# A change to a kernel

A Trainium2 kernel in raw Bass. Each change is traced through the code before it is run; then its result is given, and at the end why.

## The inputs

From the reference program:

~~~python
kernel_name = 'mk_xattn_ffn_d1_seqx_r8_371e19'
~~~

The reference program's inputs, by name, type and shape:

~~~text
x: float32 [32, 64, 128]
ctx_1024: float32 [32, 64, 128]
L0_xattn_Wq: float32 [128, 128]
L0_xattn_bq: float32 [128]
L0_xattn_Wk: float32 [128, 128]
L0_xattn_bk: float32 [128]
L0_xattn_Wv: float32 [128, 128]
L0_xattn_bv: float32 [128]
L0_ffn_gate_w: float32 [128, 8]
L0_ffn_gate_b: float32 [8]
L0_ffn_w1: float32 [8, 128, 1024]
L0_ffn_b1: float32 [8, 1024]
L0_ffn_w2: float32 [8, 512, 128]
L0_ffn_b2: float32 [8, 128]
~~~

## The kernel

This version passes the check below. Parts that the changes do not touch are left out, as marked.

~~~python
from contextlib import ExitStack
import numpy as np
import concourse.bass as bass
from concourse import mybir
F32 = mybir.dt.float32
F32R = mybir.dt.float32r
BF16 = mybir.dt.bfloat16
I32 = mybir.dt.int32
ALU = mybir.AluOpType
ACT = mybir.ActivationFunctionType
AX = mybir.AxisListType.X
P = 128
BATCH, SEQ, D = 32, 64, 128
TOK = BATCH * SEQ
NT = TOK // P
G = NT // 2
SLOTS = SEQ // 2
E = 8
FF = 512
FC = FF // P
CH = 2
XT = 256
MAX_TILES = (CH * TOK - E) // XT + E
HALVES = XT // P
AHEAD = 3
NCOL = HALVES * (MAX_TILES + AHEAD)
HOT_STARTS = (0, NT // 2, NT, CH * NT - NT // 2, CH * NT - NT // 4)
HOT_PARTS = tuple(zip(HOT_STARTS, HOT_STARTS[1:] + (CH * NT,)))
QUAD = D // 4
NEG = -3.0e38
LN_EPS = 1e-5
LOGISTIC_R, LOGISTIC_N = 3.9, 10
_W = [("ident", 128), ("fwd", 2 * 128), ("alt", 2 * 2), ("wave", 1), ("dc", 128), ("pick", 3),
      ("inv", 2 * 3 * 128), ("tri", 128), ("ones", 128), ("iota", 128), ("pcol", 1), ("choice", CH * NT),
      ("rev", E), ("steps", E), ("reset", E * NT), ("dummy", NCOL)]
COL, _at = {}, 0
# ... lines 37 to 39 left out
NCONST = _at
NFIRST = COL["inv"][0]
FROM_RE = {(0, 0, 0): (0, 1), (0, 0, 1): (2, 1), (1, 0, 0): (2, -1), (1, 0, 1): (0, 1),
           (0, 1, 0): (1, 1), (0, 1, 1): (3, 1), (1, 1, 0): (3, 1), (1, 1, 1): (1, -1)}
FROM_IM = {(0, 0, 0): (1, -1), (0, 0, 1): (3, -1), (1, 0, 0): (3, -1), (1, 0, 1): (1, 1),
           (0, 1, 0): (0, 1), (0, 1, 1): (2, 1), (1, 1, 0): (2, -1), (1, 1, 1): (0, 1)}
def constants():
# ... lines 47 to 51 left out
    def put(name, v):
        c[:, COL[name][0]:COL[name][1]] = np.asarray(v, np.float64).reshape(P, -1)
    s, k = np.arange(SEQ), np.arange(SLOTS)
    ang = 2 * np.pi * np.outer(s, k) / SEQ
    fwd = np.zeros((P, 2, 2, SLOTS))
# ... lines 57 to 60 left out
    alt = np.zeros((P, 2))
# ... lines 62 to 78 left out
    wave = np.sin(alpha * lam) * np.cos(-2.0 * lam + beta * lam ** 2)
    put("wave", np.tile(1.0 + 0.1 * wave, 2))
# ... lines 81 to 83 left out
    put("iota", np.tile(np.arange(P), (P, 1)))
    put("pcol", np.arange(P))
    put("choice", np.tile(1 + np.arange(CH * NT), (P, 1)))
    put("rev", np.tile(E - np.arange(E), (P, 1)))
    put("steps", np.tile(XT * np.arange(E), (P, 1)))
    reset = np.ones((P, E, NT))
    reset[:, :, 0] = 0
    put("reset", reset)
    put("dummy", P + CH * TOK + P * np.arange(NCOL)[None, :] + np.arange(P)[:, None])
    put("dc", np.tile(SEQ * (np.arange(P) % SLOTS == 0), (P, 1)))
    put("pick", np.eye(P)[:, :3])
    nyq = np.zeros((BATCH, NT, P))
    for b in range(BATCH):
        nyq[b, b // 2, (b % 2) * SEQ:(b % 2 + 1) * SEQ] = (-1.0) ** s * cubed[SLOTS].real / SEQ
    return c.astype(np.float32), nyq.reshape(BATCH, -1).astype(np.float32), float(mem_scale)
class Steps:
    def __init__(self, eng, sem):
        self.eng, self.sem, self.n, self.base = eng, sem, 0, 0
    def done(self, ins):
        ins.then_inc(self.sem, 1)
        self.n += 1
    def settle(self):
        self.eng.wait_ge(self.sem, self.base + self.n)
    def enter(self, at, per_body):
        self.start, self.per_body = self.n, per_body
        self.base, self.n = self.start + at * per_body, 0
    def leave(self, times):
        assert self.n == self.per_body, (self.n, self.per_body)
        self.base, self.n = 0, self.start + times * self.per_body
def build(nc, x, ctx_in, wq, bq, wk, bk, wv, bv, gate_w, gate_b, w1, b1, w2, b2, cst, nyq, out, mem_scale):
    xn_dram = nc.dram_tensor("xn_rows", [TOK, D], F32, kind="Internal").ap()
    y_rows = CH * TOK + P * NCOL
    y_dram = nc.dram_tensor("y_rows", [y_rows, D], F32, kind="Internal").ap()
    tiles = lambda ap: ap.rearrange("(t p) d -> p t d", p=P)
    x_t, ctx_t, out_t, xn_t = tiles(x), tiles(ctx_in), tiles(out), tiles(xn_dram)
    with ExitStack() as ctx:
        def sb(name, shape, dt=F32):
            return ctx.enter_context(nc.sbuf_tensor(name, shape, dt))
        def sem(name):
            return ctx.enter_context(nc.semaphore(name))
        const = sb("const", [P, NCONST])
        shared_a = sb("shared_a", [P, NT * P])
        nyq_inv = shared_a
# ... lines 127 to 129 left out
        x1_sb = sb("x1_sb", [P, NT, D])
        w_raw = sb("w_raw", [P, 3, D])
        basis = sb("basis", [P, 3, 2, 2 * D])
        bias3 = sb("bias3", [3, 3, D])
        shared_b = sb("shared_b", [P, CH * NT * NCOL])
        bsplit = shared_b[0:3, 0:4 * 3 * D].rearrange("p (n d) -> p n d", n=4)
        bhalf = sb("bhalf", [3, 3, 3 * D], BF16)
        bbasis = sb("bbasis", [P, 3, 2 * D], BF16)
        dc3 = sb("dc3", [P, P], BF16)
        gw_sb = sb("gw_sb", [P, E])
        gb_sb = sb("gb_sb", [P, 1, E])
        w1_hi = sb("w1_hi", [P, E, 2 * FF], F32R)
        w1_lo = sb("w1_lo", [P, E, 2 * FF], F32R)
        w1_spare = sb("w1_spare", [P, 2, 2 * FF])
        w2_sb = sb("w2_sb", [P, E * FC, D])
        w1_raw = [x1_sb[:].rearrange("p (e t) d -> p e (t d)", e=2), w1_spare[:],
                  w2_sb[:].rearrange("p (e n) d -> p e (n d)", e=4)]
        b1_rows = sb("b1_rows", [E * 2 * FC, P])
        b2_sb = sb("b2_sb", [P, E, D])
        b1_col = sb("b1_col", [P, E * 2 * FC])
        stats = sb("stats", [P, NT, 6])
        tok = sb("tok", [P, 16, NT])
# ... lines 152 to 165 left out
        sums_n = sb("sums_n", [P, 2, 64])
# ... lines 167 to 176 left out
        tri_b = sb("tri_b", [P, P], BF16)
        ones_b = sb("ones_b", [P, P], BF16)
# ... lines 179 to 182 left out
        iota_b = sb("iota_b", [P, P], BF16)
        choice_b = sb("choice_b", [P, CH * NT], BF16)
# ... lines 185 to 199 left out
        bank = ctx.enter_context(nc.psum_tensor("bank", [P, 8, 512], F32))
        def C(name, rows=P):
            return const[0:rows, COL[name][0]:COL[name][1]]
        def sums_from(m2, s):
            n0 = m2[:, 0].rearrange("p q (c d) -> p q c d", d=QUAD)
            n1 = m2[:, 1].rearrange("p q (c d) -> p q c d", d=QUAD)
            add = s.rearrange("p (q r d) -> p q r d", q=2, d=QUAD)[:, :, 0:5:4]
            sub = s[:, 3 * QUAD:9 * QUAD].rearrange("p (q r d) -> p q r d", q=2, d=QUAD)[:, :, 0:3:2]
            return (add, n0[:, :, ::-1], n1), (sub, n0[:, ::-1, ::-1], n1[:, ::-1])
        const_in, rest_in, ctx_in_s, w_in, small_in = (sem(n) for n in ("const_in", "rest_in", "ctx_in", "w_in", "small_in"))
        x_in = [sem(f"x_in{c}") for c in range(2)]
        bias_in, b1_in, w1_hi_ready, w1_ready = (sem(n) for n in ("bias_in", "b1_in", "w1_hi_ready", "w1_ready"))
        w1_in = [sem(f"w1_in{i}") for i in range(3)]
        w2_in, nyq_in, padded = sem("w2_in"), sem("nyq_in"), sem("padded")
        w_turned, basis_ready, parts_ready, bias_ready, b1_turned, b1_ready = (
            sem(n) for n in ("w_turned", "basis_ready", "parts_ready", "bias_ready", "b1_turned", "b1_ready"))
# ... lines 216 to 221 left out
        dft_done, spec_ready, proj_done, prod1_ready, half1_ready, prod2_ready, half2_ready, sums_ready, att_done, x1_ready = (
            sem(n) for n in ("dft_done", "spec_ready", "proj_done", "prod1_ready", "half1_ready", "prod2_ready",
                             "half2_ready", "sums_ready", "att_done", "x1_ready"))
# ... lines 225 to 239 left out
        def _(sp):
            for c in range(2):
                sp.dma_start(x_sb[:, 8 * c:8 * c + 8, :], x_t[:, 8 * c:8 * c + 8, :]).then_inc(x_in[c], 16)
            sp.dma_start(ctx_sb[:], ctx_t).then_inc(ctx_in_s, 16)
            sp.dma_start(const[:, NFIRST:], cst[:, NFIRST:]).then_inc(rest_in, 16)
            sp.wait_ge(padded, 4)
            sp.dma_start(nyq_inv[0:BATCH, :], nyq).then_inc(nyq_in, 16)
            sp.wait_ge(small_in, 48)
            for i, (first, end) in enumerate(((0, 2), (2, 4), (4, E))):
                sp.dma_start(w1_raw[i], w1[first:end].rearrange("e d h -> d e h")).then_inc(w1_in[i], 16)
            for c in range(4):
                sp.wait_ge(xn_ready, 4 * (c + 1))
                sp.dma_start(xn_t[:, 4 * c:4 * c + 4, :], q_sb[:, 4 * c:4 * c + 4, :]).then_inc(xn_out, 16)
            sp.wait_ge(w1_ready, E)
            sp.dma_start(w2_sb[:], w2.rearrange("e (c f) d -> f (e c) d", f=P)).then_inc(w2_in, 16)
            sp.wait_ge(bounds_ready, 1)
            last = sp.value_load(bounds[0:1, E - 1:E], min_val=E, max_val=MAX_TILES)
            for h in range(HALVES):
                sp.wait_ge(scattered[0][h], ((last + 1) // 2) * 16 + 16)
                sp.wait_ge(scattered[1][h], (last // 2) * 16 + 32)
            sp.wait_ge(xn_out, 64)
            y_back = y_dram[0:CH * TOK].rearrange("(c t p) d -> p c t d", p=P, c=CH)
            for c in range(4):
                for j in range(CH):
                    sp.dma_start(y_in[:, j, 4 * c:4 * c + 4, :], y_back[:, j, 4 * c:4 * c + 4, :]).then_inc(y_in_s[c], 16)
            for c in range(4):
                sp.wait_ge(res_ready, c + 1)
                sp.dma_start(out_t[:, 4 * c:4 * c + 4, :], res[:, 4 * c:4 * c + 4, :]).then_inc(out_done, 16)
            sp.wait_ge(out_done, 64)
        @block.scalar
        def _(a):
            a.dma_start(const[:, 0:NFIRST], cst[:, 0:NFIRST]).then_inc(const_in, 16)
            for i, b in enumerate((bq, bk, bv)):
                a.dma_start(bias3[:, i, :], b.partition_broadcast(3)).then_inc(bias_in, 16)
            for i, w in enumerate((wq, wk, wv)):
                a.dma_start(w_raw[:, i, :], w).then_inc(w_in, 16)
            a.dma_start(b1_rows[:], b1.rearrange("e (c f) -> (e c) f", f=P)).then_inc(b1_in, 16)
            a.dma_start(b2_sb[:].rearrange("p e d -> p (e d)"),
                        b2.rearrange("e d -> (e d)").partition_broadcast(P)).then_inc(small_in, 16)
            a.dma_start(gw_sb[:], gate_w).then_inc(small_in, 16)
            a.dma_start(gb_sb[:, 0, :], gate_b.partition_broadcast(P)).then_inc(small_in, 16)
            a.wait_ge(var_ready, 1)
            nc.scalar.activation(tok[:, 3, :], tok[:, 2, :], ACT.Sqrt).then_inc(sd_ready, 1)
            nc.scalar.activation(tok[:, 6, :], tok[:, 1, :], ACT.Sqrt, scale=float(D)).then_inc(sd_ready, 1)
            nc.scalar.activation(taken_a[:], tok[0:1, 2, 0:1], ACT.Exp)
            a.wait_ge(norm_ready, 1)
# ... lines 286 to 288 left out
            def to_basis(m, table):
                for (r, ri, c), (part, sign) in table.items():
                    at = r * 128 + ri * 64 + c * QUAD
                    nc.scalar.activation(basis[:, :, m, at:at + QUAD], turned[:, :, part * QUAD:(part + 1) * QUAD],
                                         ACT.Copy, scale=float(sign)).then_inc(basis_ready, 1)
            to_basis(0, FROM_RE)
            to_basis(1, FROM_IM)
            def high_parts(i):
                a.wait_ge(w1_in[i], 16)
                for j in range(2):
                    nc.scalar.activation(w1_hi[:, 2 * i + j, :], w1_raw[i][:, j, :], ACT.Copy).then_inc(w1_hi_ready, 1)
            high_parts(0)
            a.wait_ge(scale_ready, 1)
            def normalise(tiles):
                for t in tiles:
                    nc.scalar.activation(q_sb[:, t, :], x_sb[:, t, :], ACT.Identity,
                                         bias=tok[:, 10, t:t + 1], scale=tok[:, 9, t:t + 1]).then_inc(q_ready, 1)
            def keep_spectra(g, par):
                a.wait_ge(dft_done, g + 1)
                nc.scalar.activation(spec[:, par].rearrange("p s r n -> p (s r n)"), bank[:, par, :],
                                     ACT.Copy).then_inc(spec_ready, 1)
            def keep_q(g, par):
                a.wait_ge(proj_done, g + 1)
                nc.scalar.activation(q_basis[:, par, :], bank[:, 2 + par, 0:256], ACT.Copy).then_inc(q_basis_ready, 1)
            normalise(range(0, 4))
            keep_spectra(0, 0)
            normalise(range(4, 8))
            keep_spectra(1, 1)
            keep_q(0, 0)
            normalise(range(8, 12))
            keep_q(1, 1)
            normalise(range(12, NT))
            keep_spectra(2, 0)
            a.wait_ge(nyq_dft, 1)
            nc.scalar.activation(spec_n[:], bank[:, 7, 0:2 * BATCH], ACT.Copy).then_inc(nyq_spec, 1)
            a.wait_ge(nyq_proj, 1)
            nc.scalar.activation(q_n[:], bank[0:BATCH, 6, 0:128], ACT.Copy).then_inc(nyq_q, 1)
            high_parts(1)
            a.wait_ge(w1_in[2], 16)
            with a.Fori(1, G // 2 - 1) as i:
                for par in range(2):
                    keep_q(2 * i + par, par)
                    keep_spectra(2 * i + par + 1, 1 - par)
                    nc.scalar.activation(w1_hi[:, bass.ds(2 * i + par + 2, 1), :], w1_raw[2][:, bass.ds(2 * i + par - 2, 1), :],
                                         ACT.Copy).then_inc(w1_hi_ready, 1)
            keep_q(G - 2, 0)
            keep_spectra(G - 1, 1)
            keep_q(G - 1, 1)
            def keep_xnT(b):
                a.wait_ge(xn_turned, b + 1)
                nc.scalar.activation(xnT[:, 4 * b:4 * b + 4, :].rearrange("p t n -> p (t n)"), bank[:, b, :],
                                     ACT.Copy).then_inc(xnT_first, 1)
# ... lines 341 to 359 left out
            def keep_xT_hi(n):
                a.wait_ge(xT_turned, n + 1)
                nc.scalar.activation(xT_hi[:], bank[:, 4, 0:XT], ACT.Copy).then_inc(xT_hi_ready, 1)
# ... lines 363 to 380 left out
        def _(v):
            st = Steps(v, v_step)
            def op(fn, *args, **kw):
                if st.n:
                    st.settle()
                st.done(fn(*args, **kw))
            tt, ts, stt, cp = nc.vector.tensor_tensor, nc.vector.tensor_scalar, nc.vector.scalar_tensor_tensor, nc.vector.tensor_copy
            def ln_moments(part):
                me, mo, ve, vo = (stats[:, part, j] for j in (1, 4, 2, 5))
                st.done(tt(tok[:, 0, part], me, mo, ALU.add))
                st.done(tt(tok[:, 1, part], me, mo, ALU.subtract))
                st.done(tt(tok[:, 2, part], ve, vo, ALU.add))
                st.settle()
                st.done(ts(tok[:, 0, part], tok[:, 0, part], 0.5, None, ALU.mult))
                st.done(tt(tok[:, 1, part], tok[:, 1, part], tok[:, 1, part], ALU.mult))
                op(stt, tok[:, 1, part], tok[:, 1, part], D / 4.0, tok[:, 2, part], ALU.mult, ALU.add)
                st.settle()
                st.done(ts(tok[:, 2, part], tok[:, 1, part], 1.0 / D, LN_EPS, ALU.mult, ALU.add))
                return ts(tok[:, 1, part], tok[:, 1, part], 1.0 / D, None, ALU.mult)
            def ln_rstd(part):
                st.done(nc.vector.reciprocal(tok[:, 4, part], tok[:, 3, part]))
                op(tt, tok[:, 5, part], tok[:, 4, part], tok[:, 4, part], ALU.mult)
                op(tt, tok[:, 5, part], tok[:, 5, part], tok[:, 2, part], ALU.mult)
                op(ts, tok[:, 5, part], tok[:, 5, part], -0.5, 1.5, ALU.mult, ALU.add)
                op(tt, tok[:, 4, part], tok[:, 4, part], tok[:, 5, part], ALU.mult)
            every = slice(0, NT)
            for pad in (dc3[:], bbasis[:].rearrange("p s d -> p (s d)"), nyq_inv[:],
                        sums_n[:].rearrange("p q n -> p (q n)")):
                nc.vector.memset(pad, 0.0).then_inc(padded, 1)
            v.wait_ge(padded, 4)
            for c in range(2):
                v.wait_ge(x_in[c], 16)
                for t in range(8 * c, 8 * c + 8):
                    st.done(nc.vector.bn_stats(stats[:, t, :], x_sb[:, t, :]))
            st.settle()
            ln_moments(every).then_inc(var_ready, 1)
            v.wait_ge(var_ready, 1)
            v.wait_ge(sd_ready, 2)
            ln_rstd(every)
            st.settle()
            tt(tok[:, 5, :], tok[:, 4, :], tok[:, 6, :], ALU.mult).then_inc(norm_ready, 1)
            v.wait_ge(exp_ready, 1)
            op(ts, tok[:, 8, :], tok[:, 7, :], 1.0, None, ALU.add)
            op(nc.vector.reciprocal, tok[:, 8, :], tok[:, 8, :])
            for _ in range(LOGISTIC_N):
                op(ts, tok[:, 7, :], tok[:, 8, :], -1.0, 1.0, ALU.mult, ALU.add)
                op(stt, tok[:, 8, :], tok[:, 8, :], LOGISTIC_R, tok[:, 7, :], ALU.mult, ALU.mult)
            op(ts, tok[:, 8, :], tok[:, 8, :], 0.1, 0.95, ALU.mult, ALU.add)
            v.wait_ge(const_in, 16)
            op(stt, tok[:, 9, :], tok[:, 8, :], C("wave"), tok[:, 4, :], ALU.mult, ALU.mult)
            st.settle()
            stt(tok[:, 10, :], tok[:, 9, :], -1.0, tok[:, 0, :], ALU.mult, ALU.mult).then_inc(scale_ready, 1)
            st.done(cp(dc3[0:3, :], C("dc", 3)))
            v.wait_ge(parts_ready, 1)
            parts = bsplit[:, 2, :].rearrange("p (s d) -> p s d", s=3)
            for (r, ri, c), (part, sign) in FROM_RE.items():
                at = r * 128 + ri * 64 + c * QUAD
                ts(bbasis[0:3, :, at:at + QUAD], parts[:, :, part * QUAD:(part + 1) * QUAD], float(sign), None,
                   ALU.mult).then_inc(bias_ready, 1)
            v.wait_ge(b1_turned, 1)
            cp(b1_col[:], bank[:, 5, 0:E * 2 * FC]).then_inc(b1_ready, 1)
            v.wait_ge(rest_in, 16)
            st.done(cp(tri_b[:], C("tri")))
            st.done(cp(ones_b[:], C("ones")))
            st.done(cp(iota_b[:], C("iota")))
            st.done(cp(choice_b[:], C("choice")))
            def multiply(left, right, prod, rows=P):
                n = prod.shape[1]
                for j in range(2):
                    l = left[:, :, j * QUAD:(j + 1) * QUAD].unsqueeze(2).to_broadcast([rows, n, 4, QUAD])
                    r = right[:, 128 * j:128 * j + 128].rearrange("p (m c) -> p m c", c=QUAD).unsqueeze(
                        1).to_broadcast([rows, n, 4, QUAD])
                    o = prod[:, :, 128 * j:128 * j + 128].rearrange("p n (m c) -> p n m c", c=QUAD)
                    last = tt(o, l, r, ALU.mult)
                return last
            def combine(half, dst):
                h = half[:].rearrange("p (i q) n -> p i q n", i=2)
                st.done(tt(dst[:, :, 0, :], h[:, :, 0, 0:64], h[:, :, 1, 64:128], ALU.subtract))
                st.done(tt(dst[:, :, 1, :], h[:, :, 0, 64:128], h[:, :, 1, 0:64], ALU.add))
            def residual(g, par):
                v.wait_ge(att_done, g + 1)
                pair = bass.ds(2 * g, 2)
                tt(x1_sb[:, pair, :], x_sb[:, pair, :], bank[:, 6 + par, 0:256].rearrange("p (t d) -> p t d", t=2),
                   ALU.add).then_inc(x1_ready, 1)
            def residual_stats(g):
                v.wait_ge(x1_ready, g + 1)
                for j in range(2):
                    st.done(nc.vector.bn_stats(stats[:, bass.ds(2 * g + j, 1), :], x1_sb[:, bass.ds(2 * g + j, 1), :]))
            def finish(g, par):
                v.wait_ge(half2_ready, g + 1)
                combine(half2, mat2)
            def finish_sums(g, par):
                (o, n0, n1), (o2, m0, m1) = sums_from(mat2, sums[:, par])
                tt(o, n0, n1, ALU.add)
                tt(o2, m0, m1, ALU.subtract).then_inc(sums_ready, 1)
            def stage(g, par, residuals, has_before=True, beside=None):
                qk = bank[:, 2 + par, :].rearrange("p (s n) -> p s n", s=2)
                left = q_basis[:, par, :].rearrange("p (n d) -> p n d", n=4)
                v.wait_ge(q_basis_ready, g + 1)
                multiply(left, qk[:, 1, :], prod1).then_inc(prod1_ready, 1)
                if has_before:
                    finish(g - 1, 1 - par)
                for r, p in residuals:
                    residual(r, p)
                if has_before:
                    st.settle()
                    finish_sums(g - 1, 1 - par)
                if beside:
                    beside()
                v.wait_ge(half1_ready, g + 1)
                combine(half1, mat)
                for r, p in residuals:
                    residual_stats(r)
                st.settle()
                multiply(mat[:].rearrange("p i q d -> p (i q) d"), bank[:, 4 + par, 0:256], prod2).then_inc(prod2_ready, 1)
            STAGE_STEPS = 2 + 2 + 2
            stage(0, 0, [], has_before=False)
            stage(1, 1, [])
            def combine_n(dst):
                st.done(tt(half_n[:], prod_n[:, :, 0:128], prod_n[:, :, 128:256], ALU.add))
                st.settle()
                tt(dst[:, 0, :], half_n[:, 0, 0:64], half_n[:, 1, 64:128], ALU.subtract).then_inc(nyq_sums, 1)
                tt(dst[:, 1, :], half_n[:, 0, 64:128], half_n[:, 1, 0:64], ALU.add).then_inc(nyq_sums, 1)
# ... lines 504 to 507 left out
            def nyquist_v():
                v.wait_ge(nyq_sums, 2)
                st.done(multiply(mat_n, bank[0:BATCH, 7, 128:384], prod_n, BATCH))
            stage(2, 0, [], beside=nyquist_v)
            st.settle()
            combine_n(sums_n[0:BATCH])
            v.wait_ge(w1_ready, 2)
            stage(3, 1, [(0, 0), (1, 1)])
            with v.Fori(2, G // 2) as i:
                st.enter(i - 2, 2 * STAGE_STEPS)
                for par in range(2):
                    g = 2 * i + par
                    stage(g, par, [(g - 2, par)])
                st.leave(G // 2 - 2)
            first = slice(0, NT - 4)
            rest = slice(NT - 4, NT)
            st.settle()
            ln_moments(first).then_inc(var2_ready, 1)
            finish(G - 1, 1)
            st.settle()
            finish_sums(G - 1, 1)
            def scale2(part, n):
                v.wait_ge(var2_ready, n)
                v.wait_ge(sd2_ready, n)
                ln_rstd(part)
                st.settle()
                stt(tok[:, 10, part], tok[:, 4, part], -1.0, tok[:, 0, part], ALU.mult, ALU.mult).then_inc(scale2_ready, 1)
# ... lines 535 to 542 left out
            def keep_xnT(b):
                v.wait_ge(xn_turned, b + 1)
                cp(xnT[:, 4 * b:4 * b + 4, :].rearrange("p t n -> p (t n)"), bank[:, b, :]).then_inc(xnT_ready, 1)
            keep_xnT(2)
            HALF = NT // 2
# ... lines 548 to 550 left out
            def choose(part, src, best, onehot):
                op(nc.vector.tensor_reduce, best, src, AX, ALU.max)
                op(tt, rt[:, 0, part], src, wide(best), ALU.is_equal)
                op(tt, rt[:, 1, part], rt[:, 0, part], rev, ALU.mult)
                op(nc.vector.tensor_reduce, tok[:, 14, part], rt[:, 1, part], AX, ALU.max)
                op(tt, onehot, rev, wide(tok[:, 14, part]), ALU.is_equal)
# ... lines 557 to 579 left out
            op(nc.vector.tensor_tensor_scan, ex[:, 2, :], C("ones")[:, 0:E], ex[:, 1, :], 0.0, ALU.mult, ALU.add)
# ... lines 581 to 625 left out
            def keep_xT(n):
                v.wait_ge(xT_hi_ready, n + 1)
                tt(xT_lo[:], bank[:, 4, 0:XT], xT_hi[:].bitcast(F32), ALU.subtract).then_inc(xT_ready, 1)
            def move_x(n):
                cp(x_now[:], xg[:, bass.ds(n % 2, 1)].rearrange("p o h d -> p (o h) d")).then_inc(x_moved, 1)
# ... lines 631 to 668 left out
        def _(p):
            st = Steps(p, p_step)
            tt = nc.gpsimd.tensor_tensor
            p.wait_ge(bias_in, 48)
            p.wait_ge(const_in, 16)
            flat = bias3[:, :, :].rearrange("p s d -> p (s d)")
            copy = nc.gpsimd.tensor_copy
            pick = lambda i: C("pick", 3)[:, i:i + 1].to_broadcast([3, 3 * D])
            def chain(fn, *args):
                if st.n:
                    st.settle()
                st.done(fn(*args))
            chain(copy, bhalf[:, 0, :], flat)
            chain(tt, bsplit[:, 0, :], flat, bhalf[:, 0, :], ALU.subtract)
            chain(copy, bhalf[:, 1, :], bsplit[:, 0, :])
            chain(tt, bsplit[:, 1, :], bsplit[:, 0, :], bhalf[:, 1, :], ALU.subtract)
            chain(tt, bsplit[:, 0, :], bhalf[:, 0, :], pick(0), ALU.mult)
            chain(tt, bsplit[:, 2, :], bhalf[:, 1, :], pick(1), ALU.mult)
            chain(tt, bsplit[:, 3, :], bsplit[:, 1, :], pick(2), ALU.mult)
            chain(tt, bsplit[:, 0, :], bsplit[:, 0, :], bsplit[:, 2, :], ALU.add)
            st.settle()
            tt(bsplit[:, 2, :], bsplit[:, 0, :], bsplit[:, 3, :], ALU.add).then_inc(parts_ready, 1)
            def low_parts(experts):
                for e in experts:
                    i = min(e // 2, 2)
                    p.wait_ge(w1_in[i], 16)
                    p.wait_ge(w1_hi_ready, e + 1)
                    tt(w1_lo[:, e, :], w1_raw[i][:, e - 2 * i, :], w1_hi[:, e, :].bitcast(F32), ALU.subtract).then_inc(w1_ready, 1)
            low_parts(range(2))
            def add_halves(g):
                p.wait_ge(prod1_ready, g + 1)
                tt(half1[:], prod1[:, :, 0:128], prod1[:, :, 128:256], ALU.add).then_inc(half1_ready, 1)
                p.wait_ge(prod2_ready, g + 1)
                tt(half2[:], prod2[:, :, 0:128], prod2[:, :, 128:256], ALU.add).then_inc(half2_ready, 1)
            add_halves(0)
            add_halves(1)
            with p.Fori(2, G) as g:
                add_halves(g)
            low_parts(range(2, E))
            for n, (par, h) in enumerate((par, h) for par, h in ((0, 0), (0, 1), (1, 0), (1, 1), (1, 0), (1, 1))):
                at = CH * TOK + P * HALVES * MAX_TILES + 32 * n
                p.dma_start(y_dram[at:at + 32], const[0:32, 0:D]).then_inc(scattered[par][h], 16)
            for j in range(CH):
                n = slice(j * NT, (j + 1) * NT)
# ... lines 713 to 718 left out
            def take_waits(cell):
                tt(taken[:, cell:cell + 1], C("pcol", 1), C("pcol", 1), ALU.add)
            def gather(par, offsets):
                for h in range(HALVES):
                    nc.gpsimd.indirect_dma_start(
                        out=xg[:, par, h, :], out_offset=None, in_=xn_dram,
                        in_offset=bass.IndirectOffsetOnAxis(ap=offsets[:, h:h + 1], axis=0)).then_inc(gathered[par][h], 16)
            def take_lists(t, par, pair):
                p.wait_ge(x_moved, t + 2)
                for h in range(HALVES):
                    p.wait_ge(scattered[par][h], 16 * pair + 16 * (1 + par))
                nc.gpsimd.tensor_copy(lists_now[:, par], lists_all[:, bass.ds(t + AHEAD, 1)].rearrange(
                    "p o k h -> p (o k) h")).then_inc(lists_taken, 1)
                p.wait_ge(lists_taken, t + 1)
            def scatter(t, par):
                p.wait_ge(y_ready, t + 2)
                take_waits(1)
                for h in range(HALVES):
                    nc.gpsimd.indirect_dma_start(
                        out=y_dram, out_offset=bass.IndirectOffsetOnAxis(ap=lists_now[:, par, 1, h:h + 1], axis=0),
                        in_=y_sb[:, par, h, :], in_offset=None).then_inc(scattered[par][h], 16)
# ... lines 740 to 756 left out
        def _(pe):
            pe.sem_inc(act_ready, FC)
            pe.sem_inc(down_done, 1)
            pe.sem_inc(y_ready, 1)
            mm, tr = nc.tensor.matmul, nc.tensor.transpose
            ident = C("ident")
            pe.wait_ge(const_in, 16)
            pe.wait_ge(w_in, 48)
            for i in range(3):
                last = tr(bank[:, 6, i * D:(i + 1) * D], w_raw[:, i, :], ident)
            last.then_inc(w_turned, 1)
            pe.wait_ge(b1_in, 16)
            tr(bank[:, 5, 0:E * 2 * FC], b1_rows[:], ident[0:E * 2 * FC, 0:E * 2 * FC]).then_inc(b1_turned, 1)
            def nyquist(s, src, tiles):
                for t in tiles:
                    if s == 0:
                        pe.wait_ge(q_ready, t + 1)
                    last = mm(bank[:, 7, s * BATCH + 2 * t:s * BATCH + 2 * t + 2], src[:, t, :],
                              C("alt")[:, 2 * s:2 * s + 2], start=True, stop=True, skip_group_check=True)
                return last
            pe.wait_ge(ctx_in_s, 16)
            nyquist(1, ctx_sb, range(NT))
            def dft(g):
                if g >= 2:
                    pe.wait_ge(spec_ready, g - 1)
                y = bank[:, g % 2, :].rearrange("p (s r n) -> p s r n", s=2, r=2)
                for s, src in ((1, ctx_sb), (0, q_sb)):
                    if s == 0:
                        pe.wait_ge(q_ready, 2 * g + 2)
                    for j in range(2):
                        last = mm(y[:, s, :, 64 * j:64 * j + 64], src[:, 2 * g + j, :],
                                  C("fwd")[:, 128 * s:128 * s + 128].rearrange("p (r n) -> p r n", r=2), start=True, stop=True)
                last.then_inc(dft_done, 1)
            def project(g):
                if g >= 2:
                    pe.wait_ge(prod2_ready, g - 1)
                pe.wait_ge(spec_ready, g + 1)
                par = g % 2
                mm(bank[:, 2 + par, :], dc3[:], bbasis[:, 0:2, :].rearrange("p s d -> p (s d)"), start=True, stop=False,
                   skip_group_check=True)
                mm(bank[:, 4 + par, 0:256], dc3[:], bbasis[:, 2, :], start=True, stop=False, skip_group_check=True)
                for i in range(3):
                    dst = bank[:, 2 + par, 256 * i:256 * i + 256] if i < 2 else bank[:, 4 + par, 0:256]
                    src = spec[:, par, min(i, 1)]
                    mm(dst, src[:, 0], basis[:, i, 0, :], start=False, stop=False, skip_group_check=True)
                    last = mm(dst, src[:, 1], basis[:, i, 1, :], start=False, stop=True, skip_group_check=True)
                last.then_inc(proj_done, 1)
# ... lines 804 to 818 left out
            dft(0)
            nyquist(0, q_sb, range(0, 4))
            pe.wait_ge(basis_ready, 16)
            pe.wait_ge(bias_ready, 8)
            project(0)
            dft(1)
            nyquist(0, q_sb, range(4, 8))
            pe.wait_ge(b1_ready, 1)
            project(1)
            dft(2)
# ... lines 829 to 850 left out
            def turn_xn(tiles):
                for t in tiles:
                    pe.wait_ge(xn_ready, t + 1)
                    last = tr(bank[:, t // 4, (t % 4) * P:(t % 4 + 1) * P], q_sb[:, t, :], ident)
                    if t % 4 == 3:
                        last.then_inc(xn_turned, 1)
            def gate(tiles):
                for t in tiles:
                    if t < NT // 2:
                        pe.wait_ge(xnT_first, t // 4 + 1)
                    else:
                        pe.wait_ge(xnT_ready, t // 4 - 1)
                    mm(bank[:, 4 + t // (NT // 2), t * E:(t + 1) * E], xnT[:, t, :], gw_sb[:], start=True, stop=True).then_inc(gate_done, 1)
# ... lines 864 to 883 left out
            def turn_x():
                for h in range(HALVES):
                    last = tr(bank[:, 4, h * P:(h + 1) * P], x_now[:, h, :], ident)
                last.then_inc(xT_turned, 1)
            def keep_warm(times):
                for _ in range(times):
                    mm(bank[:, 0, 0:256], ident, C("fwd"), start=True, stop=True)
            keep_warm(8)
            pe.wait_ge(x_moved, 1)
            turn_x()
            keep_warm(2)
            pe.wait_ge(w1_ready, E)
            pe.wait_ge(w2_in, 16)
            for e in range(E):
# ... lines 898 to 917 left out
_INS = ["x", "ctx_1024", "L0_xattn_Wq", "L0_xattn_bq", "L0_xattn_Wk", "L0_xattn_bk", "L0_xattn_Wv", "L0_xattn_bv",
        "L0_ffn_gate_w", "L0_ffn_gate_b", "L0_ffn_w1", "L0_ffn_b1", "L0_ffn_w2", "L0_ffn_b2"]
def kernel(**inputs):
# ... lines 921 to 924 left out
    for name in _INS:
# ... lines 926 to 929 left out
        args.append(nc.dram_tensor(f"in_{name}", arr.shape, mybir.dt.from_np(arr.dtype), kind="ExternalInput").ap())
    cst, nyq, mem_scale = constants()
    for name, arr in (("const_table", cst), ("const_nyquist", nyq)):
        arrays[name] = arr
        args.append(nc.dram_tensor(name, arr.shape, F32, kind="ExternalInput").ap())
    out = nc.dram_tensor("out_0", (TOK, D), F32, kind="ExternalOutput").ap()
# ... lines 936 to 939 left out
~~~

## The check

Each version is built for the chip and then run in the instruction-level simulator with its race detector on. The run must end, and the outputs must be finite and agree with the reference within bounds. A version can fail by a data race, a semaphore race, a deadlock, NaN or inf, wrong values, a read of memory that it has not written, or a refusal by the build. The simulator fills memory that was never written with NaN and refuses most reads of bytes that still belong to an earlier tile. The race detector takes semaphore waits and drains, with what follows from them, as order. Queue order serves between TensorE's matmuls and transposes, except in the row-tile case below; on another engine it does not order a compute instruction's write after an earlier compute instruction's read, whatever the distance. It also counts as data races, when nothing orders them, two engines on one PSUM bank and 32-partition quadrant, reads included; two matmuls from different row tiles of one tiling mode into one bank and quadrant; and two Pool instructions in which different Q7 cores both read or both write the same 16 partitions, the cores being counted from each operand's start partition. A wait on an engine's compute instruction covers its earlier compute instructions. Most reads of SBUF or PSUM bytes last written under another tensor's name are refused, padding included.

## Change 1, to the kernel above

~~~diff
--- before.py
+++ after.py
@@ -30,7 +30,7 @@
 NEG = -3.0e38
 LN_EPS = 1e-5
 LOGISTIC_R, LOGISTIC_N = 3.9, 10
-_W = [("ident", 128), ("fwd", 2 * 128), ("alt", 2 * 2), ("wave", 1), ("dc", 128), ("pick", 3),
+_W = [("ident", 128), ("fwd", 2 * 128), ("alt", 2 * 2), ("wave", 1), ("dc", 3 * 128),
       ("inv", 2 * 3 * 128), ("tri", 128), ("ones", 128), ("iota", 128), ("pcol", 1), ("choice", CH * NT),
       ("rev", E), ("steps", E), ("reset", E * NT), ("dummy", NCOL)]
 COL, _at = {}, 0
@@ -90,8 +90,11 @@
     reset[:, :, 0] = 0
     put("reset", reset)
     put("dummy", P + CH * TOK + P * np.arange(NCOL)[None, :] + np.arange(P)[:, None])
-    put("dc", np.tile(SEQ * (np.arange(P) % SLOTS == 0), (P, 1)))
-    put("pick", np.eye(P)[:, :3])
+    dc = np.zeros((P, 3, P))
+    for part in range(3):
+        for i in range(3):
+            dc[3 * part + i, i] = SEQ * (np.arange(P) % SLOTS == 0)
+    put("dc", dc)
     nyq = np.zeros((BATCH, NT, P))
     for b in range(BATCH):
         nyq[b, b // 2, (b % 2) * SEQ:(b % 2 + 1) * SEQ] = (-1.0) ** s * cubed[SLOTS].real / SEQ
@@ -130,20 +133,22 @@
         x1_sb = sb("x1_sb", [P, NT, D])
         w_raw = sb("w_raw", [P, 3, D])
         basis = sb("basis", [P, 3, 2, 2 * D])
-        bias3 = sb("bias3", [3, 3, D])
+        bias_col = sb("bias_col", [P, 3])
+        bias_part = sb("bias_part", [P, 9], BF16)
+        bias_rest = sb("bias_rest", [P, 3])
+        ident_b = sb("ident_b", [P, P], BF16)
+        warm = sb("warm", [P, 2 * D], BF16)
         shared_b = sb("shared_b", [P, CH * NT * NCOL])
-        bsplit = shared_b[0:3, 0:4 * 3 * D].rearrange("p (n d) -> p n d", n=4)
-        bhalf = sb("bhalf", [3, 3, 3 * D], BF16)
-        bbasis = sb("bbasis", [P, 3, 2 * D], BF16)
-        dc3 = sb("dc3", [P, P], BF16)
+        bbasis = sb("bbasis", [P, 2 * D], BF16)
+        dc9 = sb("dc9", [P, 3, P], BF16)
         gw_sb = sb("gw_sb", [P, E])
         gb_sb = sb("gb_sb", [P, 1, E])
         w1_hi = sb("w1_hi", [P, E, 2 * FF], F32R)
         w1_lo = sb("w1_lo", [P, E, 2 * FF], F32R)
         w1_spare = sb("w1_spare", [P, 2, 2 * FF])
         w2_sb = sb("w2_sb", [P, E * FC, D])
-        w1_raw = [x1_sb[:].rearrange("p (e t) d -> p e (t d)", e=2), w1_spare[:],
-                  w2_sb[:].rearrange("p (e n) d -> p e (n d)", e=4)]
+        w1_late = w2_sb[:].rearrange("p (e n) d -> p e (n d)", e=4)
+        w1_pair = [x1_sb[:].rearrange("p (e t) d -> p e (t d)", e=2), w1_spare[:], w1_late[:, 0:2], w1_late[:, 2:4]]
         b1_rows = sb("b1_rows", [E * 2 * FC, P])
         b2_sb = sb("b2_sb", [P, E, D])
         b1_col = sb("b1_col", [P, E * 2 * FC])
@@ -209,7 +214,8 @@
         const_in, rest_in, ctx_in_s, w_in, small_in = (sem(n) for n in ("const_in", "rest_in", "ctx_in", "w_in", "small_in"))
         x_in = [sem(f"x_in{c}") for c in range(2)]
         bias_in, b1_in, w1_hi_ready, w1_ready = (sem(n) for n in ("bias_in", "b1_in", "w1_hi_ready", "w1_ready"))
-        w1_in = [sem(f"w1_in{i}") for i in range(3)]
+        w1_in = [sem(f"w1_in{i}") for i in range(4)]
+        ident_ready, bias_split, warm_ready, w1_first_hi = (sem(n) for n in ("ident_ready", "bias_split", "warm_ready", "w1_first_hi"))
         w2_in, nyq_in, padded = sem("w2_in"), sem("nyq_in"), sem("padded")
         w_turned, basis_ready, parts_ready, bias_ready, b1_turned, b1_ready = (
             sem(n) for n in ("w_turned", "basis_ready", "parts_ready", "bias_ready", "b1_turned", "b1_ready"))
@@ -241,12 +247,14 @@
             for c in range(2):
                 sp.dma_start(x_sb[:, 8 * c:8 * c + 8, :], x_t[:, 8 * c:8 * c + 8, :]).then_inc(x_in[c], 16)
             sp.dma_start(ctx_sb[:], ctx_t).then_inc(ctx_in_s, 16)
+            sp.dma_start(w1_pair[0], w1[0:2].rearrange("e d h -> d e h")).then_inc(w1_in[0], 16)
             sp.dma_start(const[:, NFIRST:], cst[:, NFIRST:]).then_inc(rest_in, 16)
-            sp.wait_ge(padded, 4)
+            sp.wait_ge(padded, 3)
             sp.dma_start(nyq_inv[0:BATCH, :], nyq).then_inc(nyq_in, 16)
-            sp.wait_ge(small_in, 48)
-            for i, (first, end) in enumerate(((0, 2), (2, 4), (4, E))):
-                sp.dma_start(w1_raw[i], w1[first:end].rearrange("e d h -> d e h")).then_inc(w1_in[i], 16)
+            for i in range(1, 4):
+                sp.dma_start(w1_pair[i], w1[2 * i:2 * i + 2].rearrange("e d h -> d e h")).then_inc(w1_in[i], 16)
+            sp.dma_start(b2_sb[:].rearrange("p e d -> p (e d)"),
+                         b2.rearrange("e d -> (e d)").partition_broadcast(P)).then_inc(small_in, 16)
             for c in range(4):
                 sp.wait_ge(xn_ready, 4 * (c + 1))
                 sp.dma_start(xn_t[:, 4 * c:4 * c + 4, :], q_sb[:, 4 * c:4 * c + 4, :]).then_inc(xn_out, 16)
@@ -269,13 +277,11 @@
         @block.scalar
         def _(a):
             a.dma_start(const[:, 0:NFIRST], cst[:, 0:NFIRST]).then_inc(const_in, 16)
-            for i, b in enumerate((bq, bk, bv)):
-                a.dma_start(bias3[:, i, :], b.partition_broadcast(3)).then_inc(bias_in, 16)
             for i, w in enumerate((wq, wk, wv)):
                 a.dma_start(w_raw[:, i, :], w).then_inc(w_in, 16)
+            for i, b in enumerate((bq, bk, bv)):
+                a.dma_start(bias_col[:, i:i + 1], b.unsqueeze(1)).then_inc(bias_in, 16)
             a.dma_start(b1_rows[:], b1.rearrange("e (c f) -> (e c) f", f=P)).then_inc(b1_in, 16)
-            a.dma_start(b2_sb[:].rearrange("p e d -> p (e d)"),
-                        b2.rearrange("e d -> (e d)").partition_broadcast(P)).then_inc(small_in, 16)
             a.dma_start(gw_sb[:], gate_w).then_inc(small_in, 16)
             a.dma_start(gb_sb[:, 0, :], gate_b.partition_broadcast(P)).then_inc(small_in, 16)
             a.wait_ge(var_ready, 1)
@@ -293,11 +299,10 @@
                                          ACT.Copy, scale=float(sign)).then_inc(basis_ready, 1)
             to_basis(0, FROM_RE)
             to_basis(1, FROM_IM)
-            def high_parts(i):
-                a.wait_ge(w1_in[i], 16)
-                for j in range(2):
-                    nc.scalar.activation(w1_hi[:, 2 * i + j, :], w1_raw[i][:, j, :], ACT.Copy).then_inc(w1_hi_ready, 1)
-            high_parts(0)
+            def high_part(e):
+                if e % 2 == 0:
+                    a.wait_ge(w1_in[e // 2], 16)
+                nc.scalar.activation(w1_hi[:, e, :], w1_pair[e // 2][:, e % 2, :], ACT.Copy).then_inc(w1_hi_ready, 1)
             a.wait_ge(scale_ready, 1)
             def normalise(tiles):
                 for t in tiles:
@@ -313,8 +318,8 @@
             normalise(range(0, 4))
             keep_spectra(0, 0)
             normalise(range(4, 8))
+            keep_q(0, 0)
             keep_spectra(1, 1)
-            keep_q(0, 0)
             normalise(range(8, 12))
             keep_q(1, 1)
             normalise(range(12, NT))
@@ -323,14 +328,12 @@
             nc.scalar.activation(spec_n[:], bank[:, 7, 0:2 * BATCH], ACT.Copy).then_inc(nyq_spec, 1)
             a.wait_ge(nyq_proj, 1)
             nc.scalar.activation(q_n[:], bank[0:BATCH, 6, 0:128], ACT.Copy).then_inc(nyq_q, 1)
-            high_parts(1)
-            a.wait_ge(w1_in[2], 16)
-            with a.Fori(1, G // 2 - 1) as i:
-                for par in range(2):
-                    keep_q(2 * i + par, par)
-                    keep_spectra(2 * i + par + 1, 1 - par)
-                    nc.scalar.activation(w1_hi[:, bass.ds(2 * i + par + 2, 1), :], w1_raw[2][:, bass.ds(2 * i + par - 2, 1), :],
-                                         ACT.Copy).then_inc(w1_hi_ready, 1)
+            for e in range(2, 4):
+                high_part(e)
+            for g in range(2, G - 2):
+                keep_q(g, g % 2)
+                keep_spectra(g + 1, 1 - g % 2)
+                high_part(g + 2)
             keep_q(G - 2, 0)
             keep_spectra(G - 1, 1)
             keep_q(G - 1, 1)
@@ -404,16 +407,19 @@
                 op(ts, tok[:, 5, part], tok[:, 5, part], -0.5, 1.5, ALU.mult, ALU.add)
                 op(tt, tok[:, 4, part], tok[:, 4, part], tok[:, 5, part], ALU.mult)
             every = slice(0, NT)
-            for pad in (dc3[:], bbasis[:].rearrange("p s d -> p (s d)"), nyq_inv[:],
-                        sums_n[:].rearrange("p q n -> p (q n)")):
+            nc.vector.memset(warm[:], 0.0).then_inc(warm_ready, 1)
+            for pad in (bbasis[:], nyq_inv[:], sums_n[:].rearrange("p q n -> p (q n)")):
                 nc.vector.memset(pad, 0.0).then_inc(padded, 1)
-            v.wait_ge(padded, 4)
+            v.wait_ge(padded, 3)
             for c in range(2):
                 v.wait_ge(x_in[c], 16)
                 for t in range(8 * c, 8 * c + 8):
                     st.done(nc.vector.bn_stats(stats[:, t, :], x_sb[:, t, :]))
             st.settle()
             ln_moments(every).then_inc(var_ready, 1)
+            v.wait_ge(const_in, 16)
+            cp(ident_b[:], C("ident")).then_inc(ident_ready, 1)
+            cp(dc9[:].rearrange("p i n -> p (i n)"), C("dc")).then_inc(bias_ready, 1)
             v.wait_ge(var_ready, 1)
             v.wait_ge(sd_ready, 2)
             ln_rstd(every)
@@ -422,28 +428,33 @@
             v.wait_ge(exp_ready, 1)
             op(ts, tok[:, 8, :], tok[:, 7, :], 1.0, None, ALU.add)
             op(nc.vector.reciprocal, tok[:, 8, :], tok[:, 8, :])
-            for _ in range(LOGISTIC_N):
-                op(ts, tok[:, 7, :], tok[:, 8, :], -1.0, 1.0, ALU.mult, ALU.add)
-                op(stt, tok[:, 8, :], tok[:, 8, :], LOGISTIC_R, tok[:, 7, :], ALU.mult, ALU.mult)
-            op(ts, tok[:, 8, :], tok[:, 8, :], 0.1, 0.95, ALU.mult, ALU.add)
-            v.wait_ge(const_in, 16)
+            op(ts, tok[:, 7, :], tok[:, 8, :], -1.0, 1.0, ALU.mult, ALU.add)
+            op(stt, tok[:, 8, :], tok[:, 8, :], -LOGISTIC_R * LOGISTIC_R, tok[:, 7, :], ALU.mult, ALU.mult)
+            for _ in range(LOGISTIC_N - 1):
+                op(stt, tok[:, 8, :], tok[:, 8, :], LOGISTIC_R, tok[:, 8, :], ALU.add, ALU.mult)
+            op(ts, tok[:, 8, :], tok[:, 8, :], -0.1 / LOGISTIC_R, 0.95, ALU.mult, ALU.add)
             op(stt, tok[:, 9, :], tok[:, 8, :], C("wave"), tok[:, 4, :], ALU.mult, ALU.mult)
             st.settle()
             stt(tok[:, 10, :], tok[:, 9, :], -1.0, tok[:, 0, :], ALU.mult, ALU.mult).then_inc(scale_ready, 1)
-            st.done(cp(dc3[0:3, :], C("dc", 3)))
             v.wait_ge(parts_ready, 1)
-            parts = bsplit[:, 2, :].rearrange("p (s d) -> p s d", s=3)
+            parts = bank[0:9, 5, 128:256]
             for (r, ri, c), (part, sign) in FROM_RE.items():
                 at = r * 128 + ri * 64 + c * QUAD
-                ts(bbasis[0:3, :, at:at + QUAD], parts[:, :, part * QUAD:(part + 1) * QUAD], float(sign), None,
+                ts(bbasis[0:9, at:at + QUAD], parts[:, part * QUAD:(part + 1) * QUAD], float(sign), None,
                    ALU.mult).then_inc(bias_ready, 1)
             v.wait_ge(b1_turned, 1)
-            cp(b1_col[:], bank[:, 5, 0:E * 2 * FC]).then_inc(b1_ready, 1)
-            v.wait_ge(rest_in, 16)
-            st.done(cp(tri_b[:], C("tri")))
-            st.done(cp(ones_b[:], C("ones")))
-            st.done(cp(iota_b[:], C("iota")))
-            st.done(cp(choice_b[:], C("choice")))
+            cp(b1_col[:], bank[:, 3, 0:E * 2 * FC]).then_inc(b1_ready, 1)
+            def low_part(e):
+                if e < 2:
+                    v.wait_ge(w1_first_hi, e + 1)
+                else:
+                    v.wait_ge(w1_hi_ready, e - 1)
+                tt(w1_lo[:, e, :], w1_pair[e // 2][:, e % 2, :], w1_hi[:, e, :].bitcast(F32), ALU.subtract).then_inc(w1_ready, 1)
+            v.wait_ge(w1_in[0], 16)
+            for e in range(2):
+                cp(w1_hi[:, e, :], w1_pair[0][:, e, :]).then_inc(w1_first_hi, 1)
+            for e in range(2):
+                low_part(e)
             def multiply(left, right, prod, rows=P):
                 n = prod.shape[1]
                 for j in range(2):
@@ -512,13 +523,17 @@
             st.settle()
             combine_n(sums_n[0:BATCH])
             v.wait_ge(w1_ready, 2)
+            low_part(2)
             stage(3, 1, [(0, 0), (1, 1)])
-            with v.Fori(2, G // 2) as i:
-                st.enter(i - 2, 2 * STAGE_STEPS)
-                for par in range(2):
-                    g = 2 * i + par
-                    stage(g, par, [(g - 2, par)])
-                st.leave(G // 2 - 2)
+            low_part(3)
+            v.wait_ge(rest_in, 16)
+            st.done(cp(tri_b[:], C("tri")))
+            st.done(cp(ones_b[:], C("ones")))
+            st.done(cp(iota_b[:], C("iota")))
+            st.done(cp(choice_b[:], C("choice")))
+            for g in range(4, G):
+                stage(g, g % 2, [(g - 2, g % 2)])
+                low_part(g)
             first = slice(0, NT - 4)
             rest = slice(NT - 4, NT)
             st.settle()
@@ -670,31 +685,16 @@
             st = Steps(p, p_step)
             tt = nc.gpsimd.tensor_tensor
             p.wait_ge(bias_in, 48)
-            p.wait_ge(const_in, 16)
-            flat = bias3[:, :, :].rearrange("p s d -> p (s d)")
             copy = nc.gpsimd.tensor_copy
-            pick = lambda i: C("pick", 3)[:, i:i + 1].to_broadcast([3, 3 * D])
             def chain(fn, *args):
                 if st.n:
                     st.settle()
                 st.done(fn(*args))
-            chain(copy, bhalf[:, 0, :], flat)
-            chain(tt, bsplit[:, 0, :], flat, bhalf[:, 0, :], ALU.subtract)
-            chain(copy, bhalf[:, 1, :], bsplit[:, 0, :])
-            chain(tt, bsplit[:, 1, :], bsplit[:, 0, :], bhalf[:, 1, :], ALU.subtract)
-            chain(tt, bsplit[:, 0, :], bhalf[:, 0, :], pick(0), ALU.mult)
-            chain(tt, bsplit[:, 2, :], bhalf[:, 1, :], pick(1), ALU.mult)
-            chain(tt, bsplit[:, 3, :], bsplit[:, 1, :], pick(2), ALU.mult)
-            chain(tt, bsplit[:, 0, :], bsplit[:, 0, :], bsplit[:, 2, :], ALU.add)
-            st.settle()
-            tt(bsplit[:, 2, :], bsplit[:, 0, :], bsplit[:, 3, :], ALU.add).then_inc(parts_ready, 1)
-            def low_parts(experts):
-                for e in experts:
-                    i = min(e // 2, 2)
-                    p.wait_ge(w1_in[i], 16)
-                    p.wait_ge(w1_hi_ready, e + 1)
-                    tt(w1_lo[:, e, :], w1_raw[i][:, e - 2 * i, :], w1_hi[:, e, :].bitcast(F32), ALU.subtract).then_inc(w1_ready, 1)
-            low_parts(range(2))
+            chain(copy, bias_part[:, 0:3], bias_col[:])
+            chain(tt, bias_rest[:], bias_col[:], bias_part[:, 0:3], ALU.subtract)
+            chain(copy, bias_part[:, 3:6], bias_rest[:])
+            st.settle()
+            tt(bias_part[:, 6:9], bias_rest[:], bias_part[:, 3:6], ALU.subtract).then_inc(bias_split, 1)
             def add_halves(g):
                 p.wait_ge(prod1_ready, g + 1)
                 tt(half1[:], prod1[:, :, 0:128], prod1[:, :, 128:256], ALU.add).then_inc(half1_ready, 1)
@@ -704,7 +704,6 @@
             add_halves(1)
             with p.Fori(2, G) as g:
                 add_halves(g)
-            low_parts(range(2, E))
             for n, (par, h) in enumerate((par, h) for par, h in ((0, 0), (0, 1), (1, 0), (1, 1), (1, 0), (1, 1))):
                 at = CH * TOK + P * HALVES * MAX_TILES + 32 * n
                 p.dma_start(y_dram[at:at + 32], const[0:32, 0:D]).then_inc(scattered[par][h], 16)
@@ -760,13 +759,16 @@
             pe.sem_inc(y_ready, 1)
             mm, tr = nc.tensor.matmul, nc.tensor.transpose
             ident = C("ident")
+            def keep_warm(times):
+                for _ in range(times):
+                    mm(bank[:, 0, 0:256], warm[:, 0:P], warm[:], start=True, stop=True)
+            pe.wait_ge(warm_ready, 1)
+            keep_warm(36)
             pe.wait_ge(const_in, 16)
             pe.wait_ge(w_in, 48)
             for i in range(3):
                 last = tr(bank[:, 6, i * D:(i + 1) * D], w_raw[:, i, :], ident)
             last.then_inc(w_turned, 1)
-            pe.wait_ge(b1_in, 16)
-            tr(bank[:, 5, 0:E * 2 * FC], b1_rows[:], ident[0:E * 2 * FC, 0:E * 2 * FC]).then_inc(b1_turned, 1)
             def nyquist(s, src, tiles):
                 for t in tiles:
                     if s == 0:
@@ -774,8 +776,13 @@
                     last = mm(bank[:, 7, s * BATCH + 2 * t:s * BATCH + 2 * t + 2], src[:, t, :],
                               C("alt")[:, 2 * s:2 * s + 2], start=True, stop=True, skip_group_check=True)
                 return last
+            pe.wait_ge(bias_split, 1)
+            pe.wait_ge(ident_ready, 1)
+            mm(bank[0:9, 5, 128:256], bias_part[:], ident_b[:], start=True, stop=True, skip_group_check=True).then_inc(parts_ready, 1)
             pe.wait_ge(ctx_in_s, 16)
             nyquist(1, ctx_sb, range(NT))
+            pe.wait_ge(b1_in, 16)
+            tr(bank[:, 3, 0:E * 2 * FC], b1_rows[:], ident[0:E * 2 * FC, 0:E * 2 * FC]).then_inc(b1_turned, 1)
             def dft(g):
                 if g >= 2:
                     pe.wait_ge(spec_ready, g - 1)
@@ -790,13 +797,12 @@
             def project(g):
                 if g >= 2:
                     pe.wait_ge(prod2_ready, g - 1)
-                pe.wait_ge(spec_ready, g + 1)
                 par = g % 2
-                mm(bank[:, 2 + par, :], dc3[:], bbasis[:, 0:2, :].rearrange("p s d -> p (s d)"), start=True, stop=False,
-                   skip_group_check=True)
-                mm(bank[:, 4 + par, 0:256], dc3[:], bbasis[:, 2, :], start=True, stop=False, skip_group_check=True)
                 for i in range(3):
                     dst = bank[:, 2 + par, 256 * i:256 * i + 256] if i < 2 else bank[:, 4 + par, 0:256]
+                    mm(dst, dc9[:, i, :], bbasis[:], start=True, stop=False, skip_group_check=True)
+                    if i == 0:
+                        pe.wait_ge(spec_ready, g + 1)
                     src = spec[:, par, min(i, 1)]
                     mm(dst, src[:, 0], basis[:, i, 0, :], start=False, stop=False, skip_group_check=True)
                     last = mm(dst, src[:, 1], basis[:, i, 1, :], start=False, stop=True, skip_group_check=True)
@@ -819,7 +825,7 @@
             dft(0)
             nyquist(0, q_sb, range(0, 4))
             pe.wait_ge(basis_ready, 16)
-            pe.wait_ge(bias_ready, 8)
+            pe.wait_ge(bias_ready, 9)
             project(0)
             dft(1)
             nyquist(0, q_sb, range(4, 8))
@@ -885,13 +891,13 @@
                 for h in range(HALVES):
                     last = tr(bank[:, 4, h * P:(h + 1) * P], x_now[:, h, :], ident)
                 last.then_inc(xT_turned, 1)
-            def keep_warm(times):
+            def heat(times):
                 for _ in range(times):
                     mm(bank[:, 0, 0:256], ident, C("fwd"), start=True, stop=True)
-            keep_warm(8)
+            heat(8)
             pe.wait_ge(x_moved, 1)
             turn_x()
-            keep_warm(2)
+            heat(2)
             pe.wait_ge(w1_ready, E)
             pe.wait_ge(w2_in, 16)
             for e in range(E):
~~~

### Trace

1. Hunks in order.
 - Constants: `dc` widens from 128 to 384 columns; `pick` goes.
 - Buffers: `bias3`, `bsplit`, `bhalf`, `dc3` go. `bias_col`, `bias_part`, `bias_rest`, `ident_b`, `warm`, `dc9` arrive, `bbasis` shrinks to [P,256], and `w1_raw` becomes four `w1_pair`.
 - Semaphores: four `w1_in`, plus `ident_ready`, `bias_split`, `warm_ready`, `w1_first_hi`.
 - SP: pair 0 loads early, the `small_in` wait goes, `padded` becomes 3, b2 moves to SP.
 - ScalarE: bias columns, `high_part`, `keep_q(0, 0)` before `keep_spectra(1, 1)`, loop unrolled.
 - VectorE: `warm` memset, `ident_b`/`dc9` casts, rescaled logistic map, parts read from bank 5, b1 from bank 3, `low_part`, late `rest_in` wait, unrolled stages.
 - Pool: shorter split; low parts removed.
 - TensorE: `keep_warm(36)` on bank 0, bias matmul to bank 5, b1 transpose to bank 3, per-operand bias matmul, `bias_ready` 9, `heat`.

2. Does SBUF fit? Gone: 1536 + 2304 + 1024 (`bbasis`) bytes per partition. Added: 1012 in `const`, 512 for `dc9` over `dc3`, 256, 512, and three tensors of at most 18 bytes. The net is a decrease.

3. Bias split. Each `bias_col[:, i:i+1]` is a [128,1] load and `p.wait_ge(bias_in, 48)` needs all three. `chain` settles at 1 and 2, then `st.settle()` at 3 precedes the last subtract. Columns 0:3, 3:6, 6:9 of `bias_part` are all written, and `bias_split` covers them. Every operand starts at partition 0, so each Q7 core keeps its own partitions. The third remainder rounds to bf16, as the old third part did on its way into `bbasis`.

4. Bias matmul. [128,9] against `ident_b` [128,128] gives [9,128] in bank 5, columns 128:256. `ident_b` comes after `v.wait_ge(const_in, 16)`, and TensorE waits on `ident_ready`. Row 3*part+i holds part `part` of bias i, which matches `dc[3 * part + i, i]`. Rows 9 and up of `bbasis` are zero from the memset, and `v.wait_ge(padded, 3)` orders the eight later slice writes, whose offsets 0, 32, ..., 224 fill 256 columns. `bias_ready` reaches 1 + 8 = 9. The same engine issues all nine, so the wait for 9 covers `dc9` too.

5. Bank reuse. Could project(1) overwrite bank 5 while VectorE reads the parts? `pe.wait_ge(bias_ready, 9)` comes before project(0). Bank 3 holds b1 (64 columns); `pe.wait_ge(b1_ready, 1)` comes before project(1). Bank 0 warm-up and dft(0) are both TensorE. These are ordered.

6. project(g) now issues a bias matmul before the `spec_ready` wait. For g = 2 into bank 2: earlier readers are ScalarE keep_q(0) and VectorE stage 0's first multiply. `prod2_ready` 1 follows stage 0, which itself waited on `q_basis_ready` 1, so both readers are behind it. For g = 7 the wait is 6, stage 5, same parity. Bank 4+par is read by prod2's multiply, which the same count covers.

7. Does the second `start=True` in bank 2+par damage the first group? By the Trainium skill's PSUM page, `first_mm` clears the bits of the whole 2 KiB bank but not the data. The i = 0 group has had all three matmuls by then; nothing adds to it again. i = 1 overwrites columns 256:512 and then accumulates. Sound.

8. Logistic map. With z = -Rx, x' = Rx(1-x) gives z' = z(z+R). The first `stt` gives -R²x0(1-x0) = z1; nine `(z + R) * z` steps follow, ten in all. The last line gives -0.1z/R + 0.95 = 0.1x + 0.95. Rounding grows by about e^5 over ten chaotic steps, about 1e-5 before the 0.1 factor; small. Every step uses `op`, so it settles.

9. w1 split. VectorE waits `w1_in[0]` >= 16, casts experts 0 and 1, and low_part(0), (1) wait `w1_first_hi` 1, 2. ScalarE gives high_part(2), (3), then g = 2..5 gives 4..7: `w1_hi_ready` ends at 6. low_part(2) needs 1, low_part(4) needs 3, low_part(7) needs 6: matching. Even experts wait `w1_in[e // 2]`, and VectorE inherits that order through `w1_hi_ready`. `w1_ready` counts 2 + 1 + 1 + 4 = 8 = E.

10. Aliases. Pair 0 lies in `x1_sb`, 2048 floats; its first overwrite is residual in stage(3), after `v.wait_ge(w1_ready, 2)`, which also covers the two casts. Pairs 2 and 3 lie in `w2_sb`, 4096 floats; the w2 load waits `w1_ready` 8, behind every high and low part.

11. Deadlock around the front? VectorE stops on `parts_ready`; TensorE needs `warm_ready`, `w_in`, `bias_split`, `ident_ready`, all earlier or from elsewhere. `scale_ready` precedes that stop, so ScalarE can normalise. keep_q(0) needs project(0), which needs `q_ready` 4 and spec 1: available. nyquist tiles 4..7 need `q_ready` 8, issued before keep_q(0). keep_q(1) needs project(1), whose spec 2 precedes it. At stage(3), keep_q(3) sits behind high_part(4), which needs only a DMA. No cycle.

12. Does the keep_q/keep_spectra swap race on `spec`? keep_spectra(2, 0) still follows keep_q(1), so project(0) is done. Closed.

13. Unrolled VectorE stages: without `enter`/`leave`, `base` stays 0 and `n` keeps rising, so each settle names the absolute count. The four bf16 table casts add to it before stage 4, after the `rest_in` wait.

14. Pool lost its `const_in` wait but still reads `const[0:32, 0:D]`. add_halves waits on `prod1_ready`, from VectorE after its own `const_in` wait. `pcol` lies in the rest part; prod of stage 7 follows `rest_in`. Ordered.

15. The removed SP `small_in` wait and the later VectorE `rest_in` wait may have ordered readers of `gw_sb`, `gb_sb`, `b2_sb` and `C("inv")` transitively. Those readers' own waits are in left-out lines, so this cannot be decided. The `small_in` total stays 48.

16. Nothing printed gives a fault. The riskiest new access is the bias matmul into bank 2+par ahead of `spec_ready`; `pe.wait_ge(prod2_ready, g - 1)` closes it. The remaining risk is step 15's inherited order. The forecast is a pass.

Verdict before the run: it passes the check (chance of passing: 79 in 100).

### Result

The version passed the check. It also gave the right result on a Trainium2 chip.

## Why change 1 passed

A near version failed with a semaphore race:

~~~text
SemaphoreRace: Activation (I-186) increments semaphore 109:w1_hi_ready from 2 to 3 and is not ordered after DVE (I-679)'s wait for it >= 1, which can be met by DVE (I-676) (incremented it to 1) and also by this update: on hardware the wait may pass after either.
~~~

From that version to this one (the hunks that bear on the fault; 2 others are left out):

~~~diff
--- before.py
+++ after.py
@@ -216,5 +216,5 @@
         bias_in, b1_in, w1_hi_ready, w1_ready = (sem(n) for n in ("bias_in", "b1_in", "w1_hi_ready", "w1_ready"))
         w1_in = [sem(f"w1_in{i}") for i in range(4)]
-        ident_ready, bias_split, warm_ready = (sem(n) for n in ("ident_ready", "bias_split", "warm_ready"))
+        ident_ready, bias_split, warm_ready, w1_first_hi = (sem(n) for n in ("ident_ready", "bias_split", "warm_ready", "w1_first_hi"))
         w2_in, nyq_in, padded = sem("w2_in"), sem("nyq_in"), sem("padded")
         w_turned, basis_ready, parts_ready, bias_ready, b1_turned, b1_ready = (
@@ -444,11 +444,14 @@
                    ALU.mult).then_inc(bias_ready, 1)
             v.wait_ge(b1_turned, 1)
-            cp(b1_col[:], bank[:, 5, 0:E * 2 * FC]).then_inc(b1_ready, 1)
+            cp(b1_col[:], bank[:, 3, 0:E * 2 * FC]).then_inc(b1_ready, 1)
             def low_part(e):
-                v.wait_ge(w1_hi_ready, e + 1)
+                if e < 2:
+                    v.wait_ge(w1_first_hi, e + 1)
+                else:
+                    v.wait_ge(w1_hi_ready, e - 1)
                 tt(w1_lo[:, e, :], w1_pair[e // 2][:, e % 2, :], w1_hi[:, e, :].bitcast(F32), ALU.subtract).then_inc(w1_ready, 1)
             v.wait_ge(w1_in[0], 16)
             for e in range(2):
-                cp(w1_hi[:, e, :], w1_pair[0][:, e, :]).then_inc(w1_hi_ready, 1)
+                cp(w1_hi[:, e, :], w1_pair[0][:, e, :]).then_inc(w1_first_hi, 1)
             for e in range(2):
                 low_part(e)
@@ -795,11 +798,10 @@
                 if g >= 2:
                     pe.wait_ge(prod2_ready, g - 1)
-                pe.wait_ge(spec_ready, g + 1)
                 par = g % 2
                 for i in range(3):
                     dst = bank[:, 2 + par, 256 * i:256 * i + 256] if i < 2 else bank[:, 4 + par, 0:256]
                     mm(dst, dc9[:, i, :], bbasis[:], start=True, stop=False, skip_group_check=True)
-                for i in range(3):
-                    dst = bank[:, 2 + par, 256 * i:256 * i + 256] if i < 2 else bank[:, 4 + par, 0:256]
+                    if i == 0:
+                        pe.wait_ge(spec_ready, g + 1)
                     src = spec[:, par, min(i, 1)]
                     mm(dst, src[:, 0], basis[:, i, 0, :], start=False, stop=False, skip_group_check=True)
~~~

The easiest place to break was the split of w1 high parts between two engines. VectorE now casts experts 0 and 1, and ScalarE casts 2 to 7. In the near version both engines incremented `w1_hi_ready`, and `low_part(0)` waited for it to reach 1.

The message names VectorE's I-676, likely the cast of expert 0, and ScalarE's I-186, likely `high_part(2)`. Either could meet that wait, so it did not prove that `w1_hi[:, 0, :]` was written. The rule behind the message: an increment that a wait does not count, but that could also help to meet it, must be ordered after the wait or after the increments that it counts.

Here the casts raise `w1_first_hi`, with `v.wait_ge(w1_first_hi, e + 1)`. Only ScalarE raises `w1_hi_ready`, with `v.wait_ge(w1_hi_ready, e - 1)` (1 for expert 2, 6 for expert 7). Each semaphore has one producing engine.

A second danger is in `project`. The near version issued all three `start=True` bias matmuls before any data matmul. By the Trainium skill's PSUM page, the i = 1 start clears the bits of bank 2+par, so the i = 0 data matmul would overwrite its bias. The near run stopped on the semaphore race, so its result does not show this effect. Here each operand finishes its three matmuls before the next start, and `pe.wait_ge(prod2_ready, g - 1)` still guards reuse from g = 2.

The trace in hindsight. The forecast was right. Step 9 recounts correctly: `w1_hi_ready` ends at 6 and `w1_ready` at 8. It checked that the counts match, but did not ask whether two engines could meet one wait, which is what the near version got wrong; it quoted the right semaphores without naming that risk. Step 7 decided the PSUM side: the i = 0 group has all three matmuls before the i = 1 start. Step 15 was left open because the readers' waits are in left-out lines; the pass settles it for the checker, and the chip run shows only a right result. Step 11 tested the front for a cycle but skipped the new wait in `low_part(2)`; the run ended, so no deadlock lies there.

To carry over. When work counted by one semaphore is divided between two engines, check for each wait whether the other engine's increments could also meet it; matching totals do not show that. When matmuls in one bank are reordered, check that no group is still open at another group's `start=True`.
